# A change to a kernel

A Trainium2 kernel in raw Bass. Each change is traced through the code before it is run; then its result is given, and at the end why.

## The inputs

From the reference program:

~~~python
kernel_name = 'mk_cond_seq_d4_seqx_r4_4fd675'
~~~

The reference program's inputs, by name, type and shape:

~~~text
x: float32 [8, 256, 288]
cond_1152: float32 [8, 288]
L0_cond_P: float32 [288, 64]
L0_cond_W: float32 [2016, 288]
L0_cond_b: float32 [2016]
L1_cond_W_qkv: float32 [288, 864]
L1_cond_b_qkv: float32 [864]
L1_cond_W_proj: float32 [288, 288]
L1_cond_b_proj: float32 [288]
L1_cond_W_fc1: float32 [288, 1152]
L1_cond_b_fc1: float32 [1152]
L1_cond_W_fc2: float32 [1152, 288]
L1_cond_b_fc2: float32 [288]
L1_cond_W_ada: float32 [288, 1728]
L1_cond_b_ada: float32 [1728]
L2_cond_qkv_w: float32 [288, 864]
L2_cond_qkv_b: float32 [864]
L2_cond_out_w: float32 [288, 288]
L2_cond_out_b: float32 [288]
L2_cond_w1: float32 [288, 1152]
L2_cond_b1: float32 [1152]
L2_cond_w2: float32 [1152, 288]
L2_cond_b2: float32 [288]
L2_cond_ada_w: float32 [288, 1728]
L2_cond_ada_b: float32 [1728]
L3_cond_w_adaln: float32 [288, 1728]
L3_cond_b_adaln: float32 [1728]
L3_cond_w_qkv: float32 [288, 864]
L3_cond_b_qkv: float32 [864]
L3_cond_w_proj: float32 [288, 288]
L3_cond_b_proj: float32 [288]
L3_cond_w_gate: float32 [288, 4]
L3_cond_w1: float32 [4, 288, 1152]
L3_cond_b1: float32 [4, 1152]
L3_cond_w2: float32 [4, 1152, 288]
L3_cond_b2: float32 [4, 288]
~~~

## The kernel

This version passes the check below. Parts that the changes do not touch are left out, as marked.

~~~python
from contextlib import ExitStack
import concourse.bass as bass
from concourse import mybir
F32 = mybir.dt.float32
F32R = mybir.dt.float32r
I32 = mybir.dt.int32
ALU = mybir.AluOpType
ACT = mybir.ActivationFunctionType
AX = mybir.AxisListType
B, T, C = 8, 256, 288
P = 128
KC = 96
KT = C // KC
H, HD, HP = 16, 18, 32
G = H * HP // P
HJ = P // HP
LT = T // P
NEXT_AT = 8
PSLOTS = 3
F = 4 * C
FT = F // P
E = 4
LAYERS = 3
D = 64
NSK = D * (D - 1) // 2
CB = 2
CHUNKS = B // CB
CT = CB * LT
CN = CB * T
LN_EPS = 1e-6
SCALE = float(HD) ** -0.5
ONE = HD
WTILE, WROWS = 16, NSK // 16
TAYLOR = 14
EXP_NORM = 2.0
SQUARINGS = 17
QR_ALONE = 5
QR_SERIES = TAYLOR
QR_SQUARED = D // 2 - QR_ALONE - QR_SERIES
RSQRT_SEED = 1597463007.0
MODS = 6 * C
SCRATCH_E = FT * C + KT * F
def build(nc, a):
    ctx = ExitStack()
    with ctx:
        def sb(name, shape, dt=F32):
            return ctx.enter_context(nc.sbuf_tensor(name, shape, dt))
        def sem(name):
            return ctx.enter_context(nc.semaphore(name))
# ... lines 50 to 75 left out
        wg_sb = sb("wg_sb", [KC, KT, E])
        ln = sb("ln", [P, 12, CT])
        st = sb("st", [P, CT, 6])
        rcp = sb("rcp", [P, LT, H])
        gm = sb("gm", [P, 12, CT, E])
        cmp_ = sb("cmp", [P, CT, E, E])
        s_t = sb("s_t", [KC, KT, B])
        sc_small = sb("sc_small", [D, 24])
        lg4 = o_pad[0:E, 0:2, :].rearrange("p g t -> p (g t)")
        q_t = work[:, 0:G * T].rearrange("p (g t) -> p g t", g=G)
        k_t = work[:, G * T:2 * G * T].rearrange("p (g t) -> p g t", g=G)
        p_t = work[:, 2 * G * T:2 * G * T + PSLOTS * LT * T].rearrange("p (r m t) -> p r m t", r=PSLOTS, m=LT)
        kz = [acc[:, :, :].rearrange("p a c -> p (a c)")[:, 0:HJ * T], work[:, FT * CN - HJ * T:FT * CN]]
        assert 2 * G * T + PSLOTS * LT * T + HJ * T <= FT * CN
# ... lines 90 to 93 left out
        def early(parts, n):
            v = wexp[0:parts, pos[0]:pos[0] + n]
            pos[0] += n
            assert pos[0] <= E * SCRATCH_E
            return v
# ... lines 99 to 101 left out
        bias_b = early(B, NSK)
        v0 = w0_nat[0:B, 0:NSK // C, :].rearrange("p t c -> p (t c)")
        def early2(parts, n, at=[0]):
            v = work[0:parts, at[0]:at[0] + n]
            at[0] += n
            return v
        def square8(v):
            return v.rearrange("p a c -> p (a c)")[:, 0:B * D]
# ... lines 110 to 112 left out
        at_q = early2(D, C)
# ... lines 114 to 126 left out
        sq_junk = h_t[0:D, 0, 0:C]
        dot_junk = h_t[0:D, 1, 0:C]
        l0_x = [h_t[0:KC, :, 0:T], o_t[0:KC, :, :]]
        l0_z = [h_t[0:D, 0, T:2 * T], nsm[:, 0:T]]
        l0_zr = [h_t[0:D, 1, T:2 * T], nsm[:, T:2 * T]]
        rmi = [h_t[0:D, 2, T:T + P], gate[0:D, 0, 0:P]]
        q_small = [sc_small[:, i:i + 1] for i in range(24)]
        (esel, piv, rcol, sdot, sn, sng, y0, sgnh, nb2, nbeta, dd, vpiv, uu, ww, nbv, ddv, kcol, krec, dg, rd, ry, rdd, zero, unused) = q_small[:24]
        e_small = gm[0:D, :, :, :].rearrange("p a b c -> p (a b c)")
        nrow, cur, cur2, esc, eflag = [e_small[:, i * B:(i + 1) * B] for i in range(5)]
        nmx8 = e_small[0:B, 40:41]
        nrep = e_small[0:B, 48:48 + D]
        emask = ctx.enter_context(nc.sbuf_tensor("emask", [D, B], I32))
        ps = ctx.enter_context(nc.psum_tensor("ps", [P, 8, 512], F32))
        mods_d = nc.dram_tensor("mods_scratch", (LAYERS, B, MODS), F32).ap()
        def hps(unit_k):
            return ps[0:KC, unit_k // 2, (unit_k % 2) * T:(unit_k % 2 + 1) * T]
        def l0_ps(u, k):
            return ps[0:KC, 6 * u + k // 2, (k % 2) * T:(k % 2 + 1) * T]
        max_bank = [(2, 4)[h % 2] if h < H // 2 else 2 + h % 4 for h in range(H)]
        max_before = [max([i for i in range(h) if max_bank[i] == max_bank[h]], default=None) for h in range(H)]
        names = """l_x l_p l_w0 l_b0 l_cond l_aw l_ab l_aup l_attnw l_bqk l_mlpw0 l_mlpw1 l_mlpw2 l_mlpw3 l_mlpw4 l_mlpw5 l_gate l_mods l_out l_wg
            m_tanh c_ident c_init c_fix d_chain
            e_silu e_sT e_sTo e_wT e_wTo e_v e_vo e_mod e_modo e_modT e_modTo
            q_pT q_va q_vb q_sq q_at q_vT q_vTo q_g q_no q_n q_u q_uo q_rt q_rtd
            x_up x_ant x_nr x_nro x_h x_ho x_rT x_sq x_sqo
            z_in z_xT z_xTo z_z z_zo z_zr z_zro z_d z_x z_rm
            n_xn n_T n_h
            t_qk t_qe t_v t_ve t_mx t_mxd t_nm t_nma t_s t_exp t_pv t_pve t_o t_on t_oT t_oTe t_pr t_xd kz_zero kz_even kz_odd
            m_f1 m_gelu m_f2 m_upd m_lg m_lge m_lt m_cw""".split()
        s = {n: sem(n) for n in names}
        N_INIT = 12
        block = ctx.enter_context(nc.Block())
        L = [dict(ada="L1_cond_W_ada", adab="L1_cond_b_ada", qkv="L1_cond_W_qkv", qkvb="L1_cond_b_qkv",
# ... lines 161 to 172 left out
        ATTN_DMAS = 2 * KT + 4
        MLP_DMAS = 4
        order_mlp = [(0, 0, 0), (1, 0, 1), (2, 2, 2), (2, 3, 3), (2, 0, 0), (2, 1, 1)]
        @block.sync
        def _(sp):
            sp.dma_start(cond_sb, a["cond_1152"]).then_inc(s["l_cond"], 16)
            sp.dma_start(p_nat, a["L0_cond_P"].rearrange("(k p) d -> p k d", p=KC)).then_inc(s["l_p"], 16)
            sp.dma_start(w0_nat, a["L0_cond_W"].rearrange("(t p) c -> p t c", p=WROWS)).then_inc(s["l_w0"], 16)
            sp.dma_start(bias_b, a["L0_cond_b"].partition_broadcast(B)).then_inc(s["l_b0"], 16)
            sp.dma_start(ada_w, a[L[0]["ada"]].rearrange("(k p) n -> p k n", p=KC)).then_inc(s["l_aw"], 16)
            sp.dma_start(x_sb[:, 0:B * LT, :], a["x"].rearrange("b (l p) c -> p (b l) c", p=P)).then_inc(s["l_x"], 16)
            def attention_weights(l):
                qkv = a[L[l]["qkv"]]
                for k in range(KT):
                    for which, w in ((0, wq), (1, wk)):
                        sp.dma_start(w[:, k, :, 0:HD],
                                     qkv[k * KC:(k + 1) * KC, which * C:(which + 1) * C].rearrange("p (h d) -> p h d", d=HD)
                                     ).then_inc(s["l_attnw"], 16)
                sp.dma_start(wv[0:KC, :, :], qkv[:, 2 * C:3 * C].rearrange("(k p) n -> p k n", p=KC)).then_inc(s["l_attnw"], 16)
                sp.dma_start(wv[KC:KC + 1, KT - 1, :], a[L[l]["qkvb"]][2 * C:3 * C].rearrange("(o n) -> o n", o=1)
                             ).then_inc(s["l_attnw"], 16)
                sp.dma_start(wp[0:KC, :, :], a[L[l]["proj"]].rearrange("(k p) n -> p k n", p=KC)).then_inc(s["l_attnw"], 16)
                sp.dma_start(wp[KC:KC + 1, KT - 1, :], a[L[l]["projb"]].rearrange("(o n) -> o n", o=1)
                             ).then_inc(s["l_attnw"], 16)
                for j in range(HJ):
                    for which in range(2):
                        src = a[L[l]["qkvb"]][which * C:(which + 1) * C].rearrange("(g j d) -> j d g", g=G, j=HJ)[j]
                        sp.dma_start(bqk[j * HP:j * HP + HD, which, :], src, allow_slow_non_contiguous=True
                                     ).then_inc(s["l_bqk"], 16)
            def mlp_weights(n):
                l, e, buf = order_mlp[n]
                w1, w2, b1, b2 = (a[L[l][n]] for n in ("w1", "w2", "b1", "b2"))
                if l == 2:
                    w1, w2, b1, b2 = w1[e], w2[e], b1[e], b2[e]
                sp.dma_start(w1_sb[buf], w1.rearrange("(k p) f -> p k f", p=KC)).then_inc(s[f"l_mlpw{n}"], 16)
                sp.dma_start(w2_sb[buf], w2.rearrange("(f p) c -> p f c", p=P)).then_inc(s[f"l_mlpw{n}"], 16)
                sp.dma_start(b1_sb[:, buf, :], b1.rearrange("(f p) -> p f", p=P), allow_slow_non_contiguous=True
                             ).then_inc(s[f"l_mlpw{n}"], 16)
                sp.dma_start(b2_sb[:, buf, :], b2.rearrange("(o n) -> o n", o=1)).then_inc(s[f"l_mlpw{n}"], 16)
            sp.wait_ge(s["c_init"], N_INIT)
            sp.wait_ge(s["c_fix"], 2)
            attention_weights(0)
            mlp_weights(0)
            sp.dma_start(wg_sb[:], a["L3_cond_w_gate"].rearrange("(k p) e -> p k e", p=KC)).then_inc(s["l_wg"], 16)
            sp.wait_ge(s["e_vo"], 4)
            at = 0
            for i in range(D - 1):
                n = D - 1 - i
                sp.dma_start(aup[i:i + 1, :].rearrange("p (b d) -> p b d", b=B)[:, :, i + 1:D], v0[:, at:at + n],
                             allow_slow_non_contiguous=True).then_inc(s["l_aup"], 16)
                at += n
            for l in range(LAYERS):
                if l:
                    sp.wait_ge(s["e_mod"], 4 * l)
                    sp.dma_start(ada_w, a[L[l]["ada"]].rearrange("(k p) n -> p k n", p=KC)).then_inc(s["l_aw"], 16)
                    sp.wait_ge(s["e_modo"], 4 * l)
                sp.dma_start(bias_b[:, 0:MODS], a[L[l]["adab"]].partition_broadcast(B)).then_inc(s["l_ab"], 16)
                sp.wait_ge(s["e_modo"], 4 * (l + 1))
                sp.dma_start(mods_d[l], mods_sb).then_inc(s["l_mods"], 16)
            sp.wait_ge(s["l_mods"], 16 * LAYERS)
            sp.wait_ge(s["z_d"], LT * B)
            for n in (1, 2, 3):
                mlp_weights(n)
            for l in range(LAYERS):
# ... lines 237 to 239 left out
                with sp.Fori(0, B) as b:
# ... lines 241 to 250 left out
                    sp.wait_ge(s["t_xd"], t * LT + 1)
                    sp.dma_start(gate[:, 0, :], mods_d[l, b, 2 * C:3 * C].partition_broadcast(P)).then_inc(s["l_gate"], 16)
                sp.wait_ge(s["t_xd"], (l + 1) * B * LT + 1)
                if l + 1 < LAYERS:
# ... lines 255 to 272 left out
        def _(pool):
            pool.memset(ident[:], 0.0).then_inc(s["c_ident"], 1)
            pool.memset(smask, 1.0).then_inc(s["c_ident"], 1)
            pool.wait_ge(s["c_ident"], 2)
            pool.affine_select(out=ident[:], in_=ident[:], compare_op=ALU.not_equal, fill=1.0, base=0,
                               pattern=[[-1, P]], channel_multiplier=1).then_inc(s["c_init"], 1)
            pool.affine_select(out=smask, in_=smask, compare_op=ALU.is_gt, fill=0.0, base=0,
                               pattern=[[1, D]], channel_multiplier=-1).then_inc(s["c_init"], 1)
            pool.memset(x_sb[:, B * LT:, :], 0.0).then_inc(s["c_init"], 1)
            pool.memset(wq[:], 0.0).then_inc(s["c_init"], 1)
            pool.memset(wk[:], 0.0).then_inc(s["c_init"], 1)
            pool.memset(v_sb[:], 0.0).then_inc(s["c_init"], 1)
            pool.memset(nmax[:], 0.0).then_inc(s["c_init"], 1)
            pool.memset(bqk[:], 0.0).then_inc(s["c_init"], 1)
            pool.memset(aup, 0.0).then_inc(s["c_init"], 1)
            pool.memset(vt_q, 0.0).then_inc(s["c_init"], 1)
            pool.memset(mod_t[:], 0.0).then_inc(s["c_init"], 1)
            pool.memset(sc_small[:], 0.0).then_inc(s["c_init"], 1)
            for l in range(LAYERS):
                if l == 0:
                    pool.wait_ge(s["z_x"], LT * B)
                else:
                    pool.wait_ge(s["m_upd"], passes[l] * CT + 2)
                for tile in kz:
                    pool.memset(tile, 0.0).then_inc(s["kz_zero"], 1)
        @block.scalar
        def _(act):
# ... lines 300 to 304 left out
                act.activation(w0_t[:, n // 4, (n % 4) * 4 * WROWS:(n % 4 + 1) * 4 * WROWS],
                               ps[0:KC, 1 + n % 4, 0:4 * WROWS], ACT.Copy).then_inc(s["e_wTo"], 1)
            with act.Fori(0, D // 2) as m:
                act.activation(unused, zero, ACT.Sqrt)
                for half in range(2):
                    j = m * 2 + half
                    act.wait_ge(s["q_va"], j + 1)
                    act.activation(sq_junk, ps[0:D, half, 0:C], ACT.Square, accum_out=sn).then_inc(s["q_sq"], 1)
                    act.wait_ge(s["q_sq"], j * 2 + 1)
                    act.activation(y0, sn, ACT.Sqrt).then_inc(s["q_sq"], 1)
            act.wait_ge(s["q_rt"], 1)
            act.activation(ddv, ddv, ACT.Sqrt).then_inc(s["q_rtd"], 1)
            with act.Fori(0, B // 2) as pair:
                for u in range(2):
                    act.wait_ge(s["z_xT"], pair * 2 + u + 1)
                    for k in range(KT):
# ... lines 321 to 328 left out
            def modulate(l, phase, unit, idx, cb):
                act.wait_ge(s["n_T"], unit + 1)
                for k in range(KT):
                    last = act.activation(h_t[0:KC, k, cb * T:(cb + 1) * T], hps(k), ACT.Identity,
                                          bias=mod_t[:, l, 2 * phase, k, bass.ds(idx, 1)],
                                          scale=mod_t[:, l, 2 * phase + 1, k, bass.ds(idx, 1)])
                last.then_inc(s["n_h"], 1)
            for l in range(LAYERS):
# ... lines 337 to 341 left out
                def output_transposed(t):
                    act.wait_ge(s["t_oT"], t + 1)
                    for k in range(KT):
                        last = act.activation(o_t[0:KC, k, :], hps(k), ACT.Copy)
                    last.then_inc(s["t_oTe"], 1)
                def turn(b, first):
                    t = b + l * B
                    for half in range(2):
                        for which, tile, rounded in ((0, q_t, q_r[:]), (1, k_t, k_r[:])):
                            act.wait_ge(s["t_qk"], t * 4 + half * 2 + which + 1)
                            for g in (2 * half, 2 * half + 1):
                                for to in (rounded, tile):
# ... lines 354 to 362 left out
                    for h in range(H):
# ... lines 364 to 366 left out
                        act.activation(p_t[:, h % PSLOTS, :, :], ps[:, 2 + h % HJ, :].rearrange("p (m t) -> p m t", m=LT),
                                       ACT.Exp, scale=SCALE).then_inc(s["t_exp"], 1)
                        if h == NEXT_AT + 1:
                            modulate(l, 0, b + units_a[l] + 1, b + 1, 0)
# ... lines 371 to 386 left out
                with act.Fori(0, CHUNKS) as c:
                    if l == 2:
                        act.wait_ge(s["m_lg"], c + 1)
                        act.activation(lg4, ps[0:E, 7, :], ACT.Copy).then_inc(s["m_lge"], 1)
                        act.wait_ge(s["m_cw"], c + 1)
                        act.activation(gm[:, 5, :, 0], gm[:, 4, :, 0], ACT.Tanh, scale=0.5).then_inc(s["m_tanh"], 1)
                    for ei, e in enumerate(experts[l]):
                        n = c * ne + passes[l] + ei
                        for m in range(FT):
                            act.wait_ge(s["m_f1"], n * FT + m + 1)
                            act.activation(mid[:, m, :], ps[:, 2 + m % 3, :], ACT.Gelu_apprx_tanh,
                                           bias=b1_sb[:, e, m:m + 1], scale=1.0).then_inc(s["m_gelu"], 1)
                    for i in range(CB):
                        modulate(l, 1, c * CB + units_m[l] + CB + i, c * CB + CB + i, i)
        @block.vector
        def _(dve):
            V = nc.vector
            chain = {"base": 0, "n": 0}
            def link(ins):
                chain["n"] += 1
                ins.then_inc(s["d_chain"], 1)
                dve.wait_ge(s["d_chain"], chain["base"] + chain["n"])
            class Turns:
                def __init__(self, n, per):
                    self.n, self.per = n, per
                def __enter__(self):
                    self.start = chain["base"] + chain["n"]
                    self.loop = dve.Fori(0, self.n)
                    i = self.loop.__enter__()
                    chain["base"], chain["n"] = i * self.per + self.start, 0
                    return i
                def __exit__(self, *e):
                    if e[0] is None:
                        assert chain["n"] == self.per, (chain["n"], self.per)
                    r = self.loop.__exit__(*e)
                    chain["base"], chain["n"] = self.start + self.n * self.per, 0
                    return r
            dve.wait_ge(s["c_init"], N_INIT)
            V.memset(v_sb[:, :, :, HD:HD + 1], 1.0).then_inc(s["c_fix"], 1)
            link(V.tensor_reduce(kone[:], ident[:, ONE::HP], AX.X, ALU.add))
            V.tensor_scalar(bqk[:, 1, :], bqk[:, 1, :], kone[:, 0:1], None, ALU.add).then_inc(s["c_fix"], 1)
            V.memset(o_t[KC:KC + 1, :, :], 1.0).then_inc(s["c_fix"], 1)
            V.memset(h_t[KC:KC + 1, :, :], 1.0).then_inc(s["c_fix"], 1)
            V.memset(ones[:], 1.0).then_inc(s["c_fix"], 1)
            V.memset(cmp_[:], 0.0).then_inc(s["c_fix"], 1)
            for b in range(B):
                last = V.tensor_copy(ident8[:, b * D:(b + 1) * D], ident[0:D, 0:D])
            last.then_inc(s["c_fix"], 1)
            dve.sem_inc(s["t_xd"], 1)
            dve.sem_inc(s["m_upd"], 2)
# ... lines 437 to 439 left out
            for q in range(4):
                dve.wait_ge(s["e_v"], q + 1)
                V.tensor_tensor(v0[:, q * 504:(q + 1) * 504], ps[0:B, 1 + q, 0:504], bias_b[:, q * 504:(q + 1) * 504],
                                ALU.add).then_inc(s["e_vo"], 1)
            def ada(l):
                dve.wait_ge(s["l_ab"], 16 * (l + 1))
                if l:
                    dve.wait_ge(s["l_mods"], 16 * l)
                for q in range(4):
                    dve.wait_ge(s["e_mod"], 4 * l + q + 1)
                    V.tensor_tensor(mods_sb[:, q * 432:(q + 1) * 432], ps[0:B, 1 + q, 0:432],
                                    bias_b[:, q * 432:(q + 1) * 432], ALU.add).then_inc(s["e_modo"], 1)
                dve.wait_ge(s["e_modT"], l + 1)
                mp = ps[0:KC, 5, 0:4 * KT * B].rearrange("p (a k b) -> p a k b", a=4, k=KT)
                for a_ in range(4):
                    last = V.tensor_scalar(mod_t[:, l, a_, :, 0:B], mp[:, a_, :, :], float(a_ % 2), None, ALU.add)
                    if a_ % 2:
                        last.then_inc(s["e_modTo"], 1)
            ada(0)
            dve.wait_ge(s["q_pT"], 1)
            V.tensor_copy(at_q, ps[0:D, 0, 0:C]).then_inc(s["q_at"], 1)
            V.tensor_copy(esel, ident[0:D, 0:1]).then_inc(s["q_at"], 1)
            def qr_step(j, half):
                vb = ps[0:D, 6 + half, 0:C]
                pj = bass.ds(j, 1)
                dve.wait_ge(s["q_vb"], j + 1)
                V.tensor_copy(piv, ps[0:D, 6 + half, pj])
                V.tensor_scalar(sgnh, ps[0:D, 6 + half, pj], 0.0, -0.5, ALU.is_ge, ALU.add)
                V.tensor_copy(rcol, at_q[:, pj])
                link(V.tensor_tensor_reduce(dot_junk, vb, at_q, 1.0, 0.0, ALU.mult, ALU.add, sdot))
                V.tensor_scalar(ps[0:D, 6 + half, pj], piv, 0.0, None, ALU.mult)
                dve.wait_ge(s["q_sq"], j * 2 + 2)
                V.tensor_scalar(sng, sn, 1e-36, None, ALU.max)
                link(V.tensor_scalar(y0, y0, 1e-18, None, ALU.max))
                link(V.reciprocal(ry, y0))
                link(V.scalar_tensor_tensor(nb2, sng, ry, y0, ALU.mult, ALU.add))
                link(V.tensor_tensor(nbeta, sgnh, nb2, ALU.mult))
                link(V.scalar_tensor_tensor(dd, piv, nbeta, sng, ALU.mult, ALU.add))
                V.scalar_tensor_tensor(uu, rcol, nbeta, sdot, ALU.mult, ALU.add)
                link(V.reciprocal(rdd, dd))
                link(V.tensor_scalar(ww, uu, rdd, -1.0, ALU.mult, ALU.mult))
                V.tensor_copy(esel, ident[0:D, bass.ds(j + 1, 1)])
                V.tensor_scalar(at_q[:, pj], rcol, 0.0, None, ALU.mult)
                link(V.tensor_tensor(vpiv, piv, nbeta, ALU.add))
                V.scalar_tensor_tensor(at_q, vb, ww, at_q, ALU.mult, ALU.add).then_inc(s["q_at"], 1)
                V.scalar_tensor_tensor(vt_q, vb, ident[0:D, pj], vt_q, ALU.mult, ALU.add)
                V.scalar_tensor_tensor(nbv, vpiv, ident[0:D, pj], nbv, ALU.mult, ALU.add)
                link(V.scalar_tensor_tensor(ddv, dd, ident[0:D, pj], ddv, ALU.mult, ALU.add))
            QR_LINKS = 2 * 10
            with Turns(QR_ALONE, QR_LINKS) as m:
                for half in range(2):
                    qr_step(m * 2 + half, half)
            ada(1)
            dve.wait_ge(s["l_aup"], 16 * (D - 1))
            dve.wait_ge(s["x_up"], 1)
            link(V.tensor_tensor(ant, ps[0:D, 3, :], aup, ALU.subtract))
            V.tensor_reduce(nrow, ant.rearrange("p (b d) -> p b d", b=B), AX.X, ALU.add, apply_absolute_value=True
                            ).then_inc(s["x_ant"], 1)
            dve.wait_ge(s["x_nr"], 1)
# ... lines 499 to 513 left out
            with Turns(QR_SERIES, QR_LINKS + 2) as i:
                for half in range(2):
                    qr_step((i + QR_ALONE) * 2 + half, half)
                link(V.reciprocal(krec, kcol))
                link(V.tensor_scalar(kcol, kcol, -1.0, None, ALU.add))
                dve.wait_ge(s["x_h"], i + 1)
                V.scalar_tensor_tensor(ex, ps[0:D, 3, :], krec, ident8, ALU.mult, ALU.add).then_inc(s["x_ho"], 1)
            dve.wait_ge(s["x_rT"], 1)
            V.tensor_copy(ex_t, ps[0:D, 4, :]).then_inc(s["x_sqo"], 1)
            def square(i):
                dve.wait_ge(s["x_sqo"], i + 1)
                link(V.tensor_scalar(emask[:], cur2, EXP_NORM, None, ALU.is_gt))
                mask = emask[:].unsqueeze(2).broadcast_to((D, B, D))
                dve.wait_ge(s["x_sq"], i * 2 + 2)
                halved = V.tensor_scalar(cur2, cur2, 0.5, None, ALU.mult)
                V.copy_predicated(ex.rearrange("p (b d) -> p b d", b=B), mask,
                                  ps[0:D, 3, :].rearrange("p (b d) -> p b d", b=B))
                V.copy_predicated(ex_t.rearrange("p (b d) -> p b d", b=B), mask,
                                  ps[0:D, 4, :].rearrange("p (b d) -> p b d", b=B)).then_inc(s["x_sqo"], 1)
                link(halved)
            with Turns(QR_SQUARED, QR_LINKS + 2) as i:
# ... lines 535 to 537 left out
            with Turns(SQUARINGS - QR_SQUARED, 2) as i:
                square(i + QR_SQUARED)
            dve.wait_ge(s["x_sqo"], SQUARINGS + 1)
            link(V.tensor_tensor(ex, ex, ident8, ALU.subtract))
            link(V.scalar_tensor_tensor(vt_q[:, 0:D], ident[0:D, 0:D], nbv, vt_q[:, 0:D], ALU.mult, ALU.add))
            V.reciprocal(ddv, ddv).then_inc(s["q_rt"], 1)
            dve.wait_ge(s["q_rtd"], 1)
            V.tensor_scalar(vt_q, vt_q, ddv, None, ALU.mult).then_inc(s["q_vTo"], 1)
            dve.wait_ge(s["q_vT"], 1)
            V.tensor_copy(v_nat, ps[0:KC, 0, 0:KT * D].rearrange("p (k d) -> p k d", k=KT)).then_inc(s["q_vTo"], 1)
            dve.wait_ge(s["q_g"], 1)
            gq = ps[0:D, 1, 0:D]
            link(V.tensor_tensor(nscr, gq, ident[0:D, 0:D], ALU.mult))
# ... lines 551 to 553 left out
            link(V.scalar_tensor_tensor(nn, gq, rd, smask, ALU.mult, ALU.mult))
            V.tensor_scalar(vd1, vt_q[:, 0:D], rd, None, ALU.mult).then_inc(s["q_no"], 1)
            dve.wait_ge(s["q_n"], 1)
            link(V.tensor_copy(nnt, ps[0:D, 1, 0:D]))
            V.tensor_tensor(pmt, ident[0:D, 0:D], nnt, ALU.subtract).then_inc(s["q_no"], 1)
            for r in range(5):
                dve.wait_ge(s["q_n"], 2 + 2 * r)
                V.tensor_copy(nsm[:, 0:2 * D], ps[0:D, 1, 0:2 * D]).then_inc(s["q_no"], 1)
                dve.wait_ge(s["q_n"], 3 + 2 * r)
                V.tensor_tensor(pmt, ps[0:D, 2, 0:D], pmt, ALU.add).then_inc(s["q_no"], 1)
            dve.wait_ge(s["q_u"], 1)
            V.tensor_copy(tv1, ps[0:D, 1, 0:D]).then_inc(s["q_uo"], 1)
            dve.wait_ge(s["q_u"], 2)
            link(V.tensor_scalar(u_t, ps[0:D, 2, 0:C], -1.0, None, ALU.mult))
            V.tensor_tensor(u_t[:, 0:D], u_t[:, 0:D], ident[0:D, 0:D], ALU.add).then_inc(s["q_uo"], 1)
            dve.wait_ge(s["q_u"], 3)
            V.tensor_copy(u_nat, ps[0:KC, 0, 0:KT * D].rearrange("p (k d) -> p k d", k=KT)).then_inc(s["q_uo"], 1)
            ada(2)
            dve.wait_ge(s["l_x"], 16)
            def l0_in(pair):
                for u in range(2):
                    b = pair * 2 + u
                    V.tensor_copy(xn[:, u * LT:(u + 1) * LT, :], x_sb[:, bass.ds(b * LT, LT), :]).then_inc(s["z_in"], 1)
                for u in range(2):
                    V.tensor_copy(rmi[u][:, 0:D], ex[:, bass.ds((pair * 2 + u) * D, D)])
                    V.tensor_copy(rmi[u][:, D:P], ex[:, bass.ds((pair * 2 + u) * D, D)]).then_inc(s["z_rm"], 1)
# ... lines 580 to 610 left out
            LN_LINKS = 18
            for l in range(LAYERS):
                layer_norm(0, LT, units_a[l])
                def normalise(t):
                    for lt in range(LT):
                        dve.wait_ge(s["t_o"], t * LT + lt + 1)
                        op = ps[:, 6 + lt, :].rearrange("p (h e) -> p h e", h=H)
                        link(V.reciprocal(rcp[:, lt, :], op[:, :, ONE]))
                        V.tensor_tensor(o_tok[:, lt, :].rearrange("p (h d) -> p h d", h=H), op[:, :, 0:HD],
                                        rcp[:, lt, :].unsqueeze(2).broadcast_to((P, H, HD)), ALU.mult
                                        ).then_inc(s["t_on"], 1)
                def update(b):
                    t = b + l * B
                    dve.wait_ge(s["l_gate"], (b + l * (B + B)) * 16 + 16)
                    for lt in range(LT):
                        dve.wait_ge(s["t_pr"], t * LT + lt + 1)
                        xt = x_sb[:, bass.ds(b * LT + lt, 1), :].rearrange("p o c -> p (o c)")
                        dve.wait_ge(s["t_xd"], t * LT + lt + 1)
                        link(V.tensor_tensor(upd[:], ps[:, lt, 0:C], gate[:, 0, :], ALU.mult))
                        V.tensor_tensor(xt, xt, upd[:], ALU.add).then_inc(s["t_xd"], 1)
# ... lines 631 to 636 left out
                    def add_maxima(i):
                        dve.wait_ge(s["t_nm"], t * 2 + i + 1)
                        qq = q_t[:, 2 * i:2 * i + 2, :].rearrange("p g t -> p (g t)")
                        V.tensor_tensor(qq, ps[:, 6 + i, :], qq, ALU.add).then_inc(s["t_nma"], 1)
# ... lines 641 to 658 left out
                with Turns(CHUNKS, LN_LINKS + (CT if l < 2 else CT + GATE_LINKS)) as c:
# ... lines 660 to 688 left out
                    for ei, e in enumerate(experts[l]):
                        n = c * ne + passes[l] + ei
                        for i in range(CT):
# ... lines 692 to 698 left out
                            elif ei == 0:
                                V.tensor_scalar(acc[:, i, :], src, gm[:, 6, i, e:e + 1], None, ALU.mult).then_inc(s["m_upd"], 1)
                            else:
                                dve.wait_ge(s["m_upd"], n * CT + i + 2 - CT + 1)
# ... lines 703 to 710 left out
                if l < 2:
                    dve.wait_ge(s["m_upd"], passes[l + 1] * CT + 2)
                    dve.wait_ge(s["n_T"], units_m[l] + CB * (CHUNKS + 1))
        @block.tensor
        def _(pe):
            pe.wait_ge(s["c_init"], N_INIT)
            pe.wait_ge(s["c_fix"], 7)
            pe.wait_ge(s["e_silu"], 1)
            for k in range(KT):
                last = pe.transpose(ps[0:KC, 0, k * B:(k + 1) * B], silu_sb[:, k * KC:(k + 1) * KC], ident[0:B, 0:B])
            last.then_inc(s["e_sT"], 1)
            pe.wait_ge(s["l_w0"], 16)
            for n in range(12):
# ... lines 724 to 731 left out
            for q in range(4):
# ... lines 733 to 735 left out
                last.then_inc(s["e_v"], 1)
            def ada(l):
                pe.wait_ge(s["l_aw"], 16 * (l + 1))
                if l == 0:
                    pe.wait_ge(s["e_vo"], 4)
                for q in range(4):
                    for k in range(KT):
                        last = pe.matmul(ps[0:B, 1 + q, 0:432], s_t[:, k, :], ada_w[:, k, q * 432:(q + 1) * 432],
                                         start=(k == 0), stop=(k == KT - 1))
                    last.then_inc(s["e_mod"], 1)
                pe.wait_ge(s["e_modo"], 4 * (l + 1))
                for a_, part in enumerate((0, 1, 3, 4)):
                    for k in range(KT):
                        last = pe.transpose(ps[0:KC, 5, (a_ * KT + k) * B:(a_ * KT + k + 1) * B],
                                            mods_sb[:, part * C + k * KC:part * C + (k + 1) * KC], ident[0:B, 0:B])
                last.then_inc(s["e_modT"], 1)
                pe.wait_ge(s["e_modTo"], 2 * (l + 1))
            ada(0)
            pe.wait_ge(s["l_p"], 16)
            for k in range(KT):
                last = pe.transpose(ps[0:D, 0, k * KC:(k + 1) * KC], p_nat[:, k, :], ident[0:KC, 0:KC])
            last.then_inc(s["q_pT"], 1)
            def qr_step(j, half):
                pe.wait_ge(s["q_at"], j + 2)
                pe.matmul(ps[:, 6 + half, 0:C], esel.broadcast_to((D, P)), at_q, start=True, stop=True).then_inc(s["q_vb"], 1)
                pe.matmul(ps[:, half, 0:C], esel.broadcast_to((D, P)), at_q, start=True, stop=True).then_inc(s["q_va"], 1)
            with pe.Fori(0, QR_ALONE) as m:
                for half in range(2):
                    qr_step(m * 2 + half, half)
            pe.wait_ge(s["q_sq"], 4 * QR_ALONE)
            ada(1)
            pe.wait_ge(s["l_aup"], 16 * (D - 1))
            for b in range(B):
                last = pe.transpose(ps[0:D, 3, b * D:(b + 1) * D], aup[:, b * D:(b + 1) * D], ident[0:D, 0:D])
            last.then_inc(s["x_up"], 1)
            pe.wait_ge(s["x_ant"], 1)
            pe.transpose(ps[0:B, 4, 0:D], nrow, ident[0:D, 0:D]).then_inc(s["x_nr"], 1)
            pe.wait_ge(s["x_ant"], 2)
            pe.matmul(ps[0:D, 4, 0:B], nrep, ident[0:B, 0:B], start=True, stop=True).then_inc(s["x_nr"], 1)
            with pe.Fori(0, QR_SERIES) as i:
                qr_step((i + QR_ALONE) * 2, 0)
# ... lines 777 to 781 left out
                last.then_inc(s["x_h"], 1)
                qr_step((i + QR_ALONE) * 2 + 1, 1)
            pe.wait_ge(s["x_ho"], TAYLOR + 1)
            for b in range(B):
                last = pe.transpose(ps[0:D, 4, b * D:(b + 1) * D], ex[:, b * D:(b + 1) * D], ident[0:D, 0:D])
            last.then_inc(s["x_rT"], 1)
            def square(i):
                pe.wait_ge(s["x_sqo"], i + 1)
                pe.matmul(ps[:, 3, 0:D], ex_t[:, 0:P], ex[:, 0:D], start=True, stop=True)
                for b in range(1, B):
                    bb = slice(b * D, (b + 1) * D)
                    last = pe.matmul(ps[0:D, 3, bb], ex_t[:, bb], ex[:, bb], start=True, stop=True)
                last.then_inc(s["x_sq"], 1)
            def square_t():
                for b in range(B):
                    bb = slice(b * D, (b + 1) * D)
                    last = pe.matmul(ps[0:D, 4, bb], ex[:, bb], ex_t[:, bb], start=True, stop=True)
                last.then_inc(s["x_sq"], 1)
# ... lines 800 to 804 left out
            with pe.Fori(0, SQUARINGS - QR_SQUARED) as i:
                square(i + QR_SQUARED)
                square_t()
            pe.wait_ge(s["x_sqo"], SQUARINGS + 1)
            pe.wait_ge(s["q_vTo"], 1)
            for k in range(KT):
                last = pe.transpose(ps[0:KC, 0, k * D:(k + 1) * D], vt_q[:, k * KC:(k + 1) * KC], ident[0:D, 0:D])
            last.then_inc(s["q_vT"], 1)
            pe.wait_ge(s["q_vTo"], 2)
            for k in range(KT):
                last = pe.matmul(ps[0:D, 1, 0:D], v_nat[:, k, :], v_nat[:, k, :], start=(k == 0), stop=(k == KT - 1))
            last.then_inc(s["q_g"], 1)
            pe.wait_ge(s["q_no"], 1)
            pe.transpose(ps[0:D, 1, 0:D], nn, ident[0:D, 0:D]).then_inc(s["q_n"], 1)
            for r in range(5):
                pe.wait_ge(s["q_no"], 2 + 2 * r)
                pe.matmul(ps[0:D, 1, 0:D], nnt, nn, start=True, stop=True)
                pe.matmul(ps[0:D, 1, D:2 * D], nn, nnt, start=True, stop=True).then_inc(s["q_n"], 1)
                pe.wait_ge(s["q_no"], 3 + 2 * r)
                pe.matmul(ps[0:D, 2, 0:D], nn, pmt, start=True, stop=True).then_inc(s["q_n"], 1)
            pe.wait_ge(s["q_no"], 12)
            pe.matmul(ps[0:D, 1, 0:D], pmt, vd1, start=True, stop=True).then_inc(s["q_u"], 1)
            pe.wait_ge(s["q_uo"], 1)
            pe.matmul(ps[0:D, 2, 0:C], tv1, vt_q, start=True, stop=True).then_inc(s["q_u"], 1)
            pe.wait_ge(s["q_uo"], 2)
            for k in range(KT):
                last = pe.transpose(ps[0:KC, 0, k * D:(k + 1) * D], u_t[:, k * KC:(k + 1) * KC], ident[0:D, 0:D])
            last.then_inc(s["q_u"], 1)
            pe.wait_ge(s["q_uo"], 3)
            ada(2)
            with pe.Fori(0, B // 2) as pair:
# ... lines 836 to 855 left out
            def transposes(unit, cb):
                pe.wait_ge(s["n_xn"], unit + 1)
                for k in range(KT):
                    for lt in range(LT):
                        last = pe.transpose(ps[0:KC, k // 2, (k % 2) * T + lt * P:(k % 2) * T + (lt + 1) * P],
                                            xn[:, cb * LT + lt, k * KC:(k + 1) * KC], ident[:])
                last.then_inc(s["n_T"], 1)
# ... lines 863 to 867 left out
                def output(t):
                    pe.wait_ge(s["t_pve"], t * 2 + 2)
                    for lt in range(LT):
                        for g in range(G):
                            last = pe.transpose(ps[:, 6 + lt, g * P:(g + 1) * P], o_pad[:, g, lt * P:(lt + 1) * P], ident[:])
                        last.then_inc(s["t_o"], 1)
                def output_transpose(t):
                    pe.wait_ge(s["t_on"], t * LT + LT)
                    for k in range(KT):
                        for lt in range(LT):
                            last = pe.transpose(ps[0:KC, k // 2, (k % 2) * T + lt * P:(k % 2) * T + (lt + 1) * P],
                                                o_tok[:, lt, k * KC:(k + 1) * KC], ident[:])
                    last.then_inc(s["t_oT"], 1)
                def project(t, lt):
                    pe.wait_ge(s["t_oTe"], t + 1)
                    for k in range(KT):
                        kk = KC + (k == KT - 1)
                        last = pe.matmul(ps[:, lt, 0:C], o_t[0:kk, k, lt * P:(lt + 1) * P], wp[0:kk, k, :],
                                         start=(k == 0), stop=(k == KT - 1))
                    last.then_inc(s["t_pr"], 1)
                def turn(b, first):
                    t = b + l * B
                    def qk(which, g):
                        for k in range(KT):
                            last = pe.matmul(ps[:, 2 + 2 * which + g // 2, (g % 2) * T:(g % 2 + 1) * T],
                                             (wq, wk)[which][:, k, g * HJ:(g + 1) * HJ, :].rearrange("p h d -> p (h d)"),
                                             h_t[0:KC, k, 0:T], start=(k == 0), stop=(k == KT - 1))
                        if g % 2 == 1:
                            last.then_inc(s["t_qk"], 1)
                    def v(lt):
                        for k in range(KT):
                            kk = KC + (k == KT - 1)
                            last = pe.matmul(ps[:, 6 + lt, 0:C], h_t[0:kk, k, lt * P:(lt + 1) * P], wv[0:kk, k, :],
                                             start=(k == 0), stop=(k == KT - 1))
                        last.then_inc(s["t_v"], 1)
                    def scores(*heads):
                        for h in heads:
                            g, r = h // HJ, slice(h % HJ * HP, (h % HJ + 1) * HP)
                            if h == 0 or h == H // 2:
                                pe.wait_ge(s["t_qe"], t * 4 + (2 if h == 0 else 4))
                            if max_before[h] is not None:
                                pe.wait_ge(s["t_mxd"], t * H + max_before[h] + 1)
                            for lt in range(LT):
                                last = pe.matmul(ps[:, max_bank[h], lt * T:(lt + 1) * T], q_r[r, g, lt * P:(lt + 1) * P],
                                                 k_r[r, g, :], start=True, stop=True)
                            last.then_inc(s["t_mx"], 1)
                    def maxima(i):
                        pe.wait_ge(s["t_mxd"], t * H + (i + 1) * H // 2)
                        pe.wait_ge(s["t_ve"], t * LT + i + 1)
                        for g in (2 * i, 2 * i + 1):
                            for lt in range(LT):
                                last = pe.transpose(ps[:, 6 + i, (g % 2) * T + lt * P:(g % 2) * T + (lt + 1) * P],
                                                    nmax[:, lt, g * HJ:(g + 1) * HJ, :].rearrange("p h e -> p (h e)"), ident[:])
                        last.then_inc(s["t_nm"], 1)
# ... lines 922 to 950 left out
                    def values(h):
                        g, r = h // HJ, slice(h % HJ * HP, (h % HJ + 1) * HP)
                        pe.wait_ge(s["t_exp"], t * H + h + 1)
                        for m in range(LT):
                            last = pe.matmul(ps[r, 6 + g // 2, (g % 2) * T:(g % 2 + 1) * T], v_sb[:, m, h, :],
                                             p_t[:, h % PSLOTS, m, :], start=(m == 0), stop=(m == LT - 1))
                        last.then_inc(s["t_pv"], 1)
# ... lines 958 to 1027 left out
GATE_LINKS = 12
_INS = ['x', 'cond_1152', 'L0_cond_P', 'L0_cond_W', 'L0_cond_b', 'L1_cond_W_qkv', 'L1_cond_b_qkv', 'L1_cond_W_proj',
# ... lines 1030 to 1034 left out
_OUTS = [((B, T, C), 'float32')]
def kernel(**inputs):
# ... lines 1037 to 1042 left out
    for name in _INS:
        a = _np.ascontiguousarray(inputs[name])
        arrays[f"in_{name}_dram"] = a
        args[name] = nc.dram_tensor(f"in_{name}_dram", a.shape, _mybir.dt.from_np(a.dtype), kind="ExternalInput").ap()
    for i, (shape, dtype) in enumerate(_OUTS):
        dt = _mybir.dt.from_np(_np.dtype(dtype))
        args["out"] = nc.dram_tensor(f"out_{i}_dram", shape, dt, kind="ExternalOutput").ap()
# ... lines 1050 to 1054 left out
~~~

## The check

Each version is built for the chip and then run in the instruction-level simulator with its race detector on. The run must end, and the outputs must be finite and agree with the reference within bounds. A version can fail by a data race, a semaphore race, a deadlock, NaN or inf, wrong values, a read of memory that it has not written, or a refusal by the build. The simulator fills memory that was never written with NaN and refuses most reads of bytes that still belong to an earlier tile.

## Change 1, to the kernel above

~~~diff
--- before.py
+++ after.py
@@ -34,7 +34,7 @@
 TAYLOR = 14
 EXP_NORM = 2.0
 SQUARINGS = 17
-QR_ALONE = 5
+QR_ALONE = 8
 QR_SERIES = TAYLOR
 QR_SQUARED = D // 2 - QR_ALONE - QR_SERIES
 RSQRT_SEED = 1597463007.0
@@ -80,7 +80,7 @@
         gm = sb("gm", [P, 12, CT, E])
         cmp_ = sb("cmp", [P, CT, E, E])
         s_t = sb("s_t", [KC, KT, B])
-        sc_small = sb("sc_small", [D, 24])
+        sc_small = sb("sc_small", [D, 25])
         lg4 = o_pad[0:E, 0:2, :].rearrange("p g t -> p (g t)")
         q_t = work[:, 0:G * T].rearrange("p (g t) -> p g t", g=G)
         k_t = work[:, G * T:2 * G * T].rearrange("p (g t) -> p g t", g=G)
@@ -130,8 +130,8 @@
         l0_z = [h_t[0:D, 0, T:2 * T], nsm[:, 0:T]]
         l0_zr = [h_t[0:D, 1, T:2 * T], nsm[:, T:2 * T]]
         rmi = [h_t[0:D, 2, T:T + P], gate[0:D, 0, 0:P]]
-        q_small = [sc_small[:, i:i + 1] for i in range(24)]
-        (esel, piv, rcol, sdot, sn, sng, y0, sgnh, nb2, nbeta, dd, vpiv, uu, ww, nbv, ddv, kcol, krec, dg, rd, ry, rdd, zero, unused) = q_small[:24]
+        q_small = [sc_small[:, i:i + 1] for i in range(25)]
+        (esel, piv, rcol, sdot, sn, sng, y0, sgnh, nb2, nbeta, dd, vpiv, uu, ww, nbv, ddv, kcol, krec, dg, rd, ry, rdd, zero, unused, tiny) = q_small[:25]
         e_small = gm[0:D, :, :, :].rearrange("p a b c -> p (a b c)")
         nrow, cur, cur2, esc, eflag = [e_small[:, i * B:(i + 1) * B] for i in range(5)]
         nmx8 = e_small[0:B, 40:41]
@@ -148,7 +148,7 @@
         names = """l_x l_p l_w0 l_b0 l_cond l_aw l_ab l_aup l_attnw l_bqk l_mlpw0 l_mlpw1 l_mlpw2 l_mlpw3 l_mlpw4 l_mlpw5 l_gate l_mods l_out l_wg
             m_tanh c_ident c_init c_fix d_chain
             e_silu e_sT e_sTo e_wT e_wTo e_v e_vo e_mod e_modo e_modT e_modTo
-            q_pT q_va q_vb q_sq q_at q_vT q_vTo q_g q_no q_n q_u q_uo q_rt q_rtd
+            q_pT q_vb q_sn q_sq q_at q_vT q_vTo q_g q_no q_n q_u q_uo q_rt q_rtd
             x_up x_ant x_nr x_nro x_h x_ho x_rT x_sq x_sqo
             z_in z_xT z_xTo z_z z_zo z_zr z_zro z_d z_x z_rm
             n_xn n_T n_h
@@ -210,10 +210,6 @@
                              ).then_inc(s[f"l_mlpw{n}"], 16)
                 sp.dma_start(b2_sb[:, buf, :], b2.rearrange("(o n) -> o n", o=1)).then_inc(s[f"l_mlpw{n}"], 16)
             sp.wait_ge(s["c_init"], N_INIT)
-            sp.wait_ge(s["c_fix"], 2)
-            attention_weights(0)
-            mlp_weights(0)
-            sp.dma_start(wg_sb[:], a["L3_cond_w_gate"].rearrange("(k p) e -> p k e", p=KC)).then_inc(s["l_wg"], 16)
             sp.wait_ge(s["e_vo"], 4)
             at = 0
             for i in range(D - 1):
@@ -221,12 +217,17 @@
                 sp.dma_start(aup[i:i + 1, :].rearrange("p (b d) -> p b d", b=B)[:, :, i + 1:D], v0[:, at:at + n],
                              allow_slow_non_contiguous=True).then_inc(s["l_aup"], 16)
                 at += n
+            sp.dma_start(bias_b[:, 0:MODS], a[L[0]["adab"]].partition_broadcast(B)).then_inc(s["l_ab"], 16)
+            sp.wait_ge(s["c_fix"], 2)
+            attention_weights(0)
+            mlp_weights(0)
+            sp.dma_start(wg_sb[:], a["L3_cond_w_gate"].rearrange("(k p) e -> p k e", p=KC)).then_inc(s["l_wg"], 16)
             for l in range(LAYERS):
                 if l:
                     sp.wait_ge(s["e_mod"], 4 * l)
                     sp.dma_start(ada_w, a[L[l]["ada"]].rearrange("(k p) n -> p k n", p=KC)).then_inc(s["l_aw"], 16)
                     sp.wait_ge(s["e_modo"], 4 * l)
-                sp.dma_start(bias_b[:, 0:MODS], a[L[l]["adab"]].partition_broadcast(B)).then_inc(s["l_ab"], 16)
+                    sp.dma_start(bias_b[:, 0:MODS], a[L[l]["adab"]].partition_broadcast(B)).then_inc(s["l_ab"], 16)
                 sp.wait_ge(s["e_modo"], 4 * (l + 1))
                 sp.dma_start(mods_d[l], mods_sb).then_inc(s["l_mods"], 16)
             sp.wait_ge(s["l_mods"], 16 * LAYERS)
@@ -308,10 +309,10 @@
                 act.activation(unused, zero, ACT.Sqrt)
                 for half in range(2):
                     j = m * 2 + half
-                    act.wait_ge(s["q_va"], j + 1)
-                    act.activation(sq_junk, ps[0:D, half, 0:C], ACT.Square, accum_out=sn).then_inc(s["q_sq"], 1)
-                    act.wait_ge(s["q_sq"], j * 2 + 1)
-                    act.activation(y0, sn, ACT.Sqrt).then_inc(s["q_sq"], 1)
+                    act.wait_ge(s["q_vb"], j + 1)
+                    act.activation(sq_junk, ps[0:D, 6 + half, 0:C], ACT.Square, accum_out=sn).then_inc(s["q_sn"], 1)
+                    act.wait_ge(s["q_sn"], j + 1)
+                    act.activation(y0, sn, ACT.Sqrt, bias=tiny, scale=1.0).then_inc(s["q_sq"], 1)
             act.wait_ge(s["q_rt"], 1)
             act.activation(ddv, ddv, ACT.Sqrt).then_inc(s["q_rtd"], 1)
             with act.Fori(0, B // 2) as pair:
@@ -423,6 +424,7 @@
                     return r
             dve.wait_ge(s["c_init"], N_INIT)
             V.memset(v_sb[:, :, :, HD:HD + 1], 1.0).then_inc(s["c_fix"], 1)
+            V.memset(tiny, 1e-36).then_inc(s["c_fix"], 1)
             link(V.tensor_reduce(kone[:], ident[:, ONE::HP], AX.X, ALU.add))
             V.tensor_scalar(bqk[:, 1, :], bqk[:, 1, :], kone[:, 0:1], None, ALU.add).then_inc(s["c_fix"], 1)
             V.memset(o_t[KC:KC + 1, :, :], 1.0).then_inc(s["c_fix"], 1)
@@ -455,22 +457,20 @@
                     last = V.tensor_scalar(mod_t[:, l, a_, :, 0:B], mp[:, a_, :, :], float(a_ % 2), None, ALU.add)
                     if a_ % 2:
                         last.then_inc(s["e_modTo"], 1)
-            ada(0)
             dve.wait_ge(s["q_pT"], 1)
             V.tensor_copy(at_q, ps[0:D, 0, 0:C]).then_inc(s["q_at"], 1)
             V.tensor_copy(esel, ident[0:D, 0:1]).then_inc(s["q_at"], 1)
             def qr_step(j, half):
                 vb = ps[0:D, 6 + half, 0:C]
                 pj = bass.ds(j, 1)
-                dve.wait_ge(s["q_vb"], j + 1)
+                dve.wait_ge(s["q_sn"], j + 1)
                 V.tensor_copy(piv, ps[0:D, 6 + half, pj])
                 V.tensor_scalar(sgnh, ps[0:D, 6 + half, pj], 0.0, -0.5, ALU.is_ge, ALU.add)
                 V.tensor_copy(rcol, at_q[:, pj])
                 link(V.tensor_tensor_reduce(dot_junk, vb, at_q, 1.0, 0.0, ALU.mult, ALU.add, sdot))
                 V.tensor_scalar(ps[0:D, 6 + half, pj], piv, 0.0, None, ALU.mult)
-                dve.wait_ge(s["q_sq"], j * 2 + 2)
                 V.tensor_scalar(sng, sn, 1e-36, None, ALU.max)
-                link(V.tensor_scalar(y0, y0, 1e-18, None, ALU.max))
+                dve.wait_ge(s["q_sq"], j + 1)
                 link(V.reciprocal(ry, y0))
                 link(V.scalar_tensor_tensor(nb2, sng, ry, y0, ALU.mult, ALU.add))
                 link(V.tensor_tensor(nbeta, sgnh, nb2, ALU.mult))
@@ -485,11 +485,11 @@
                 V.scalar_tensor_tensor(vt_q, vb, ident[0:D, pj], vt_q, ALU.mult, ALU.add)
                 V.scalar_tensor_tensor(nbv, vpiv, ident[0:D, pj], nbv, ALU.mult, ALU.add)
                 link(V.scalar_tensor_tensor(ddv, dd, ident[0:D, pj], ddv, ALU.mult, ALU.add))
-            QR_LINKS = 2 * 10
+            QR_LINKS = 2 * 9
             with Turns(QR_ALONE, QR_LINKS) as m:
                 for half in range(2):
                     qr_step(m * 2 + half, half)
-            ada(1)
+            ada(0)
             dve.wait_ge(s["l_aup"], 16 * (D - 1))
             dve.wait_ge(s["x_up"], 1)
             link(V.tensor_tensor(ant, ps[0:D, 3, :], aup, ALU.subtract))
@@ -520,6 +520,7 @@
                 V.scalar_tensor_tensor(ex, ps[0:D, 3, :], krec, ident8, ALU.mult, ALU.add).then_inc(s["x_ho"], 1)
             dve.wait_ge(s["x_rT"], 1)
             V.tensor_copy(ex_t, ps[0:D, 4, :]).then_inc(s["x_sqo"], 1)
+            ada(1)
             def square(i):
                 dve.wait_ge(s["x_sqo"], i + 1)
                 link(V.tensor_scalar(emask[:], cur2, EXP_NORM, None, ALU.is_gt))
@@ -714,7 +715,7 @@
         @block.tensor
         def _(pe):
             pe.wait_ge(s["c_init"], N_INIT)
-            pe.wait_ge(s["c_fix"], 7)
+            pe.wait_ge(s["c_fix"], 8)
             pe.wait_ge(s["e_silu"], 1)
             for k in range(KT):
                 last = pe.transpose(ps[0:KC, 0, k * B:(k + 1) * B], silu_sb[:, k * KC:(k + 1) * KC], ident[0:B, 0:B])
@@ -750,7 +751,6 @@
                                             mods_sb[:, part * C + k * KC:part * C + (k + 1) * KC], ident[0:B, 0:B])
                 last.then_inc(s["e_modT"], 1)
                 pe.wait_ge(s["e_modTo"], 2 * (l + 1))
-            ada(0)
             pe.wait_ge(s["l_p"], 16)
             for k in range(KT):
                 last = pe.transpose(ps[0:D, 0, k * KC:(k + 1) * KC], p_nat[:, k, :], ident[0:KC, 0:KC])
@@ -758,12 +758,10 @@
             def qr_step(j, half):
                 pe.wait_ge(s["q_at"], j + 2)
                 pe.matmul(ps[:, 6 + half, 0:C], esel.broadcast_to((D, P)), at_q, start=True, stop=True).then_inc(s["q_vb"], 1)
-                pe.matmul(ps[:, half, 0:C], esel.broadcast_to((D, P)), at_q, start=True, stop=True).then_inc(s["q_va"], 1)
             with pe.Fori(0, QR_ALONE) as m:
                 for half in range(2):
                     qr_step(m * 2 + half, half)
-            pe.wait_ge(s["q_sq"], 4 * QR_ALONE)
-            ada(1)
+            ada(0)
             pe.wait_ge(s["l_aup"], 16 * (D - 1))
             for b in range(B):
                 last = pe.transpose(ps[0:D, 3, b * D:(b + 1) * D], aup[:, b * D:(b + 1) * D], ident[0:D, 0:D])
@@ -785,6 +783,8 @@
             for b in range(B):
                 last = pe.transpose(ps[0:D, 4, b * D:(b + 1) * D], ex[:, b * D:(b + 1) * D], ident[0:D, 0:D])
             last.then_inc(s["x_rT"], 1)
+            pe.wait_ge(s["x_sqo"], 1)
+            ada(1)
             def square(i):
                 pe.wait_ge(s["x_sqo"], i + 1)
                 pe.matmul(ps[:, 3, 0:D], ex_t[:, 0:P], ex[:, 0:D], start=True, stop=True)
~~~

### Trace

1. The hunks, in order.
- `QR_ALONE` 5 to 8; `QR_SQUARED` becomes 32 − 8 − 14 = 10.
- `sc_small` grows to [64, 25]; new name `tiny` is column 24.
- Semaphore `q_va` goes, `q_sn` comes.
- SP: `attention_weights(0)`, `mlp_weights(0)` and the `wg_sb` load, with the `c_fix` ≥ 2 wait, move behind the `aup` DMAs; the layer-0 `bias_b` load moves out of the loop, right after the `aup` DMAs.
- ACT: the Square reads bank `6 + half`, waits `q_vb`, increments `q_sn`; the Sqrt takes `bias=tiny`, increments `q_sq` once per j.
- DVE: `memset(tiny)` is added as second `c_fix` increment; `ada(0)` moves behind the first QR loop; `qr_step` waits `q_sn`, drops the linked `y0` clamp, waits `q_sq` ≥ j + 1; `QR_LINKS` 18; `ada(1)` moves behind the `ex_t` copy.
- PE: `c_fix` wait 7 to 8; the `q_va` matmul and the `q_sq` wait go; `ada(0)` moves behind the first loop; `ada(1)` follows a new wait `x_sqo` ≥ 1.

2. Counts. Links in `qr_step`: reduce, `ry`, `nb2`, `nbeta`, `dd`, `rdd`, `ww`, `vpiv`, `ddv` make 9, so 2 × 9 agrees. QR turns total 8 + 14 + 10 = 32, as in ACT's `Fori(0, D // 2)`; the remaining squarings are 17 − 10 = 7. `c_fix` now has 8 increments, and PE waits for 8. The new operand `tiny` is a [64, 1] fp32 SBUF column, the same 64 partitions as `sn`.

3. `c_fix` ≥ 2 on SP. The DVE increments, in program order:
- before: `v_sb` ones (1), `bqk[:, 1, :] + kone` (2);
- after: `v_sb` ones (1), `tiny` (2), `bqk` (3).

The wait guarded the `bqk` DMAs in `attention_weights(0)` against the DVE read-modify-write of `bqk`. Value 2 is now meant for `tiny`. Is the DMA still behind the `bqk` op? SP first passes `sp.wait_ge(s["e_vo"], 4)`. DVE increments `e_vo` after `e_v`, which PE posts after `pe.wait_ge(s["c_fix"], 8)`. All 8 increments have therefore landed before the wait is reached, the `bqk` op among them. The data is ordered. For the semaphore: the second increment has a single producer queue, and the Trainium skill, "PSUM — Partial Sum Buffer", calls the VectorE queue strict FIFO. The wait is already met by ordered increments when SP arrives, so it is redundant. It stays a small risk of C.

4. `tiny`. Pool zeroes `sc_small[:]` under `c_init`; DVE writes 1e-36 after `c_init` ≥ 12. The first ACT read follows `q_sn` ≥ 1, which follows `q_vb` ≥ 1 from PE, behind `c_fix` ≥ 8. Written before read. With `sn` = 0 the Sqrt sees 1e-36, a normal fp32 number, so `y0` ≈ 1e-18 as with the old clamp.

5. Shared bank `6 + half`. For j = 0: PE waits `q_at` ≥ 2, writes bank 6, `q_vb` = 1. ACT reads it, `q_sn` = 1. DVE waits `q_sn` ≥ 1 before any read or write of bank 6. That page requires two engines kept apart per bank × quadrant, even for reads; ACT's read is complete first. Reuse: PE at j = 2 writes bank 6 after `q_at` ≥ 4, posted in DVE step 1, behind the final `link` of step 0 that follows the last `vb` read. At j = 63, bank 7 waits `q_at` ≥ 65, posted in step 62. The same chain as before, now also covering ACT through `q_sn`.

6. `sn` and `y0` across steps. ACT writes `sn` at j + 1 after `q_vb` ≥ j + 2, behind `q_at` ≥ j + 3, the `at_q` update in DVE step j, after several links past the `sng` and `nb2` reads. Within a step, `sng` is written with no link of its own, then `link(V.reciprocal(ry, y0))`, then `nb2` reads `sng`. Before the change `sng` also relied on a later link; one link still stands between writer and reader, and the wait on it follows in the FIFO. `sng` reads `sn` after `q_sn`; `ry` reads `y0` after `q_sq` ≥ j + 1.

7. Removed waits. `pe.wait_ge(s["q_sq"], 4 * QR_ALONE)` kept ACT's read of bank 1 apart from `ada` writes. ACT no longer reads banks 0 or 1 in QR. The `q_va` matmul overwrote bank 0 after `q_at`; without it bank 0 is next written after `q_vTo` ≥ 1.

8. The `P` transpose into bank 0 now comes without `ada(0)` in front. Who last read bank 0? The `silu` transposes land there, and their copy into `s_t` is left out (lines 300–304, 437–439, 724–735). The printed `ada(0)` reads `s_t` with no `e_sTo` wait, and `v0` sums over PSUM banks 1–4 under `e_v`; so PE meets `e_sTo` earlier, before the `e_v` matmuls, by the printed `ada` having none. The exact line is not printed, and nothing printed shows a conflict.

9. `bias_b` layer 0. The load overwrites `bias_b[:, 0:1728]` after `e_vo` ≥ 4, the last DVE reads of the old bias. The `aup` DMAs read `v0`, a view of `w0_nat`, not `bias_b`. `l_ab` = 16 is waited for in DVE `ada(0)`; the next `l_ab` DMA waits `e_modo` ≥ 4, so only one is in flight.

10. `ada(0)` at its new place. PE waits `l_aw` ≥ 16 and `e_vo` ≥ 4, writes banks 1–4 and 5, and ends on `e_modTo` ≥ 2 after `e_modo` ≥ 4. Then bank 3 takes the `aup` transposes, with DVE's reads finished. DVE reaches `ada(0)` after step 15, which needs only `q_sn` ≥ 16 from PE's loop. SP's `l_ab` needs only `e_vo`. No cycle forms.

11. `ada(1)` at its new place. PE writes banks 1–4. Bank 3's last read is the `ex` update, covered by `x_ho` ≥ 15; bank 4's is the `ex_t` copy, covered by `x_sqo` ≥ 1. Does 1 come from that copy alone? Later increments sit in `square`, after DVE `ada(1)`, which waits on PE's `e_mod`. SP reloads `ada_w` after `e_mod` ≥ 4 and `bias_b` after `e_modo` ≥ 4; DVE waits `l_ab` ≥ 32 and `l_mods` ≥ 16 before rewriting `mods_sb`. Bank 5's earlier reads closed at `e_modTo` ≥ 2. `square(0)` writes banks 3 and 4 after `e_modTo` ≥ 4. `ada(2)` keeps its place and its thresholds.

12. Weighing. No fault is certain on the printed lines. The riskiest new access is ACT's read of bank `6 + half`, closed by `dve.wait_ge(s["q_sn"], j + 1)`. Next come the shifted `c_fix` ≥ 2, covered by `c_fix` ≥ 8 through `e_vo`, and the bank 0 write whose guard is left out. The forecast is a pass, with a race as the remaining risk.

Verdict before the run: it passes the check (chance of passing: 72 in 100).

### Result

The version passed the check.

## Why change 1 passed

A near version failed with a data race:

~~~text
PsumBankConflict: PSUM bank conflict (core 0): DVE READ(ps) and the earlier PE WRITE(ps) both use PSUM bank 4, partitions 0-31, and nothing orders them: the earlier instruction is PE instruction #274 and engine DVE is only synchronized with PE instructions through #264.
Prior Instruction I-4899 :  PE Matmult out=[dt.float32@ps_set+2048:[[4096, 8], [1, 432]]] in=[dt.float32@wexp_set+18000:[[24192, 96], [1, 432]], dt.float32@s_t_set:[[24, 96], [1, 8]]] start_tensor_calc=True stop_tensor_calc=False tile_size=(128, 32) tile_position=(0, 0) 
[cut]
~~~

From that version to this one:

~~~diff
--- before.py
+++ after.py
@@ -784,4 +784,5 @@
                 last = pe.transpose(ps[0:D, 4, b * D:(b + 1) * D], ex[:, b * D:(b + 1) * D], ident[0:D, 0:D])
             last.then_inc(s["x_rT"], 1)
+            pe.wait_ge(s["x_sqo"], 1)
             ada(1)
             def square(i):
~~~

The weakest place is the new position of `ada(1)` on PE. It now follows the transposes of `ex` into bank 4, which post `x_rT`. DVE answers with `V.tensor_copy(ex_t, ps[0:D, 4, :]).then_inc(s["x_sqo"], 1)`, while `ada` writes `ps[0:B, 1 + q, 0:432]`, bank 4 at q = 3. The other waits in `ada(1)` say nothing about that copy: `l_aw` ≥ 32 counts a DMA that SP issues after `e_mod` ≥ 4, which is posted in `ada(0)`, and `e_modo` ≥ 8 and `e_modTo` ≥ 4 come after the matmuls. Only `pe.wait_ge(s["x_sqo"], 1)` orders the pair.

The near version lacks that line. Its message names a PE write at offset 2048 = 4 × 512, 8 partitions, 432 columns, first of its group, reading `s_t`: an `ada` matmul with q = 3, k = 0, that of `ada(1)`, whose matmuls are the first PE writes behind the place of the missing wait; #274 is ten after #264, which fits nine matmuls for q = 0 to 2 and then this one. The DVE read is cut from the message; the diff points to the `ex_t` copy, the one printed DVE read of PSUM between the `ex` update, which PE already waits for through `x_ho` ≥ 15, and `x_sqo` = 1; it is synchronised with PE only through `x_rT`.

The rule comes from the Trainium skill, "PSUM — Partial Sum Buffer": two engines on one bank × quadrant need a semaphore between them. The message agrees. In the original kernel `ada(1)` stood before the `aup` transposes and ended on `e_modTo` ≥ 4, and PE's `square` already waited on `x_sqo`. The pass settles nothing about the chip (not run).

The trace in hindsight. Step 11 decided it: it named the `ex_t` copy as bank 4's last read, covered by `x_sqo` ≥ 1. Step 12 ranked ACT's bank `6 + half` read as riskiest and omitted this pair.

Step 10 is false in "step 15, which needs only `q_sn` ≥ 16 from PE's loop": ACT posts `q_sn`, and step 15 also waits `q_sq` ≥ 16. Step 11 is false in "`square(0)` writes banks 3 and 4": PE's `square` writes bank 3 only, and `square_t` writes bank 4.

Step 8 inferred an unprinted `e_sTo` wait; step 7's next write to bank 0 passes over left-out loop lines. For the checker, the result settles the bank 0 doubt and the `c_fix` ≥ 2 doubt of step 3.

To carry over. When a block of matmuls is moved in raw Bass, list the PSUM banks it writes and find the last other-engine reader of each bank at the new place. Check that PE waits on an increment attached to that read, to a later compute instruction or an explicit drain of the same engine, or to a compute instruction of another engine that has itself waited for one of these, as `q_at` covers ACT's read through `q_sn`.
